# A change to a kernel

A Trainium2 kernel in raw Bass for eight cores. Each change is traced through the code before it is run; then its result is given, and at the end why.

## The inputs

The reference program's inputs, by name, type and shape, before any split over the cores:

~~~text
x: float32 [8, 256, 1024]
itok_B_0_23: int32 [8]
itok_B_2_6: int32 [8]
itok_B_4_50: int32 [8]
itok_B_3_7: int32 [8]
L0_cond_W: float32 [1024, 1024]
L0_cond_b: float32 [1024]
L0_cond_lora_As: float32 [32, 1024, 16]
L0_cond_lora_Bs: float32 [32, 16, 1024]
L1_cond_W_gate: float32 [2752, 1024]
L1_cond_W_up: float32 [2752, 1024]
L1_cond_W_down: float32 [1024, 2752]
L1_cond_A_gate: float32 [1, 16, 16, 1024]
L1_cond_B_gate: float32 [1, 16, 2752, 16]
L1_cond_A_up: float32 [1, 16, 16, 1024]
L1_cond_B_up: float32 [1, 16, 2752, 16]
L1_cond_A_down: float32 [1, 16, 16, 2752]
L1_cond_B_down: float32 [1, 16, 1024, 16]
L2_cond_A: float32 [64, 1024, 16]
L2_cond_B: float32 [64, 16, 1024]
L3_cond_A: float32 [8, 1024, 16]
L3_cond_B: float32 [8, 16, 1024]
~~~

## The kernel

This version passes the check below.

~~~python
from contextlib import ExitStack
import numpy as np
import concourse.bass as bass
from concourse import mybir
ALU = mybir.AluOpType
ACT = mybir.ActivationFunctionType
F32 = mybir.dt.float32
F32R = mybir.dt.float32r
I32 = mybir.dt.int32
CORES = 8
P = 128
TB, H, F, RANK = 256, 1024, 2752, 16
KH = H // P
FULL = F // P
TAIL = F - FULL * P
NF = FULL + 1
GRP = 4 * RANK
N_L0, N_L1, N_L2, N_L3 = 32, 16, 64, 8
SCALE0, SCALE1 = 2.0, 0.5
assert 2 * TAIL == P and 2 * GRP == P
BLK = KH
UNIT = BLK * P
U_GU = KH
U_TAIL = U_GU + 2 * FULL
U_DT = U_TAIL + 1
U_DN = U_DT + 1
N_UNITS = U_DN + KH * FULL // BLK
assert KH * FULL % BLK == 0 and U_TAIL % 2 == 0
N_LOADS = (N_UNITS + 1) // 2
EARLY = 3
RAWS = 3
RING = 4
G_A0, G_B0, G_AGU, G_BGU, G_AD, G_UA2, G_V, G_BD, G_UR, G_S23, N_GATHERS = range(11)
BGU_PARTS = 4
BGU_COLS = F // BGU_PARTS
assert F % BGU_PARTS == 0
F_A0, F_B0, F_AGU, F_AD, F_A2V, F_BD, F_UR, F_UV, F_S23 = 1, 2, 3, 5, 8, 10, 11, 12, 13
F_BGU = [4, 6, 7, 9]
X_PARTS = [(0, 1), (1, 3), (3, 5), (5, 8)]
W_PARTS = [(0, 0, 2), (0, 2, 4), (0, 4, 6), (0, 6, 8), (1, 0, 4), (1, 4, 8), (2, 0, 8), (3, 0, 8)]
OUT_DVE = [(0, 1), (1, 2), (2, 4)]
OUT_ACT = [(4, 5), (5, 6), (6, 8)]
OUT_ORDER = [0, 4, 1, 5, 2, 3, 6, 7]
assert W_PARTS[-1][0] + 1 <= RING
T_0, T_GU, T_D, T_UV = range(1, 5)
def split_count(u):
    if u <= W_PARTS[-1][0]:
        return sum(w <= u for w, _, _ in W_PARTS)
    return len(W_PARTS) + u - W_PARTS[-1][0]
def part_of(parts, k):
    return [k < b for _, b in parts].index(True)
def ring_index(u):
    return u if u < U_DT else u - 1
def group_count(f, up):
    return KH + 2 * f + (2 if up and f < FULL else 1)
def down_count(m):
    return KH + 2 * FULL + 1 + m + 1
def down_unit(m):
    return U_DN + ((FIRST_TAIL_AT if m == 0 else (m + 1) * FULL - 1) // BLK)
FIRST_TAIL_AT = FULL + 8
TAIL_HI_AT = {1: 19, 2: 9, 3: 10, 4: 9, 5: 10, 6: 9}
FOLD_AT = 9
FOLD_A_AT = 15
N_ZEROED = 8
FIRST_ADD = 2
WARM_UP = 14
WIDE = range(KH - 1)
HIDDEN_LAG = 2
def bgu_part(f):
    return min(((f + 1) * P - 1) // BGU_COLS, BGU_PARTS - 1)
def adapted_layers(nc, x, bias_mask, ids_rule, weights, last_weights, a0, b0, agu, bgu, ad, ua2, v, bd, ur, s23,
                   out):
    with ExitStack() as ctx:
        def sb(name, shape, dt):
            return ctx.enter_context(nc.sbuf_tensor(name, shape, dt))
        def sem(name):
            return ctx.enter_context(nc.semaphore(name))
        x_both = sb("x_both", [P, KH, 2, TB], F32R)
        x1_both = sb("x1_both", [P, KH, 2, TB], F32R)
        act_both = sb("act_both", [P, FULL, 2, TB], F32R)
        xhi, x1hi, acthi = (t[:, :, 0, :] for t in (x_both, x1_both, act_both))
        xlo, x1lo, actlo = (t[:, :, 1, :] for t in (x_both, x1_both, act_both))
        tail_act = sb("tail_act", [P, TB], F32R)
        tail_rows = sb("tail_rows", [P, TB], F32R)
        whi = sb("whi", [P, RING, UNIT], F32R)
        wlo = sb("wlo", [P, RING, UNIT], F32R)
        dt_hi = sb("dt_hi", [P, UNIT], F32R)
        dt_lo = sb("dt_lo", [P, UNIT], F32R)
        raw = sb("raw", [P, RAWS, 2 * UNIT], F32)
        res = sb("res", [P, KH, TB], F32)
        a0_raw = sb("a0_raw", [P, KH * RANK], F32)
        agu_raw = sb("agu_raw", [P, KH * 2 * RANK], F32)
        ad_raw = sb("ad_raw", [P, NF * RANK], F32)
        ua2_raw = sb("ua2_raw", [P, 2 * KH * RANK], F32)
        v_raw = sb("v_raw", [P, KH * RANK], F32)
        b_raw = sb("b_raw", [P, H], F32)
        bgu_raw = sb("bgu_raw", [P, F], F32)
        a_first = sb("a_first", [P, KH, P], F32R)
        agu_f = sb("agu_f", [P, KH, P], F32R)
        ad_f = sb("ad_f", [P, NF, P], F32R)
        b_first = sb("b_first", [P, H], F32R)
        bgu_f = sb("bgu_f", [P, NF * P], F32R)
        fold_low = sb("fold_low", [P, RANK], F32)
        fold_sum = sb("fold_sum", [GRP, RANK], F32)
        fold_hi = sb("fold_hi", [GRP, RANK], F32R)
        fold_rows = sb("fold_rows", [P, RANK], F32R)
        r0 = sb("r0", [P, TB], F32R)
        r_gate = sb("r_gate", [P, TB], F32R)
        r_up = sb("r_up", [P, TB], F32R)
        r_gu = sb("r_gu", [P, TB], F32R)
        r_uv = sb("r_uv", [P, TB], F32R)
        rows_sum = sb("rows_sum", [P, TB], F32)
        rows_hi = sb("rows_hi", [P, TB], F32R)
        gate_act = sb("gate_act", [P, 2, TB], F32)
        hidden = sb("hidden", [P, 2, TB], F32)
        bias_mask_sb = sb("bias_mask_sb", [P, KH + 2], F32)
        bias_sb, mask_sb = bias_mask_sb[:, 0:KH], bias_mask_sb[:, KH:KH + 2]
        warm = sb("warm", [P, 1], F32)
        warm_w = sb("warm_w", [P, P], F32R)
        unit_matrix = sb("unit_matrix", [P, P], F32R)
        warm_x = sb("warm_x", [P, TB], F32R)
        ids_rule_sb = sb("ids_rule_sb", [P, 3, N_GATHERS], I32)
        row_of = sb("row_of", [P, N_GATHERS], I32)
        bgu_rows = sb("bgu_rows", [P, BGU_PARTS], I32)
        bgu_rule = sb("bgu_rule", [P, 2, BGU_PARTS], I32)
        acc = [ctx.enter_context(nc.psum_tensor(f"acc{i}", [P, 2 * TB], F32)) for i in range(4)]
        proj = [ctx.enter_context(nc.psum_tensor(f"proj{i}", [P, 2 * TB], F32)) for i in range(4)]
        out_bank = {0: acc[0], 4: acc[1], 1: acc[2], 5: acc[3], 2: proj[1], 6: proj[2]}
        t0, tgu, td = proj[0], proj[1], proj[2]
        tuv = proj[0][:, 0:TB]
        fold_low_ps, fold_ps = proj[3][0:GRP - RANK, RANK:2 * RANK], proj[3][0:GRP, 0:RANK]
        fold_a_ps = proj[1][:, 0:KH * RANK]
        ids_in = sem("ids_in")
        bias_mask_in = sem("bias_mask_in")
        x_in = [sem(f"x_in{k}") for k in range(len(X_PARTS))]
        first_in = [sem(f"first_in{n}") for n in range(len(W_PARTS) + 2)]
        raw_in = [sem(f"raw_in{s}") for s in range(RAWS)]
        scaled_ids = sem("scaled_ids")
        bgu_ruled = sem("bgu_ruled")
        rows_known = sem("rows_known")
        gathered_bgu = [sem(f"gathered_bgu{n}") for n in range(BGU_PARTS)]
        gathered = [sem(f"gathered{g}") for g in range(N_GATHERS)]
        factor_hi = sem("factor_hi")
        factor_done = sem("factor_done")
        zeroed = sem("zeroed")
        warm_set = sem("warm_set")
        warm_zeroed = sem("warm_zeroed")
        hi_done = sem("hi_done")
        split_done = sem("split_done")
        unit_used = sem("unit_used")
        x_hi = sem("x_hi")
        x_split = sem("x_split")
        x1_part = sem("x1_part")
        x1_done = sem("x1_done")
        x1_hi = sem("x1_hi")
        x1_split = sem("x1_split")
        x2_part = sem("x2_part")
        x2_done = sem("x2_done")
        x2_hi = sem("x2_hi")
        x2_split = sem("x2_split")
        t_full = sem("t_full")
        t_low = sem("t_low")
        t_whole = sem("t_whole")
        t_rounded = sem("t_rounded")
        rows_ready = sem("rows_ready")
        group_done = sem("group_done")
        gate_low = sem("gate_low")
        gate_whole = sem("gate_whole")
        up_low = sem("up_low")
        up_whole = sem("up_whole")
        silu_done = sem("silu_done")
        prod_done = sem("prod_done")
        act_hi = sem("act_hi")
        act_split = sem("act_split")
        fold_full = sem("fold_full")
        fold_copied = sem("fold_copied")
        fold_added = sem("fold_added")
        fold_rounded = sem("fold_rounded")
        fold_ready = sem("fold_ready")
        v_folded = sem("v_folded")
        x4_sum = sem("x4_sum")
        x4_done = sem("x4_done")
        x4_copied = sem("x4_copied")
        unit_made = sem("unit_made")
        out_done = sem("out_done")
        block = ctx.enter_context(nc.Block())
        def copies(factor, g):
            return factor[:, :, g:g + 3 * RANK].rearrange("p k (g r) -> p k g r", g=3)
        def by_tile(t):
            return t.rearrange("p (k r) -> p k r", r=RANK)
        def agu_src(part):
            return by_tile(agu_raw[:, part * KH * RANK:(part + 1) * KH * RANK])
        u_src, a2_src = (by_tile(ua2_raw[:, n * KH * RANK:(n + 1) * KH * RANK]) for n in range(2))
        def bgu_cuts(n):
            lo, hi = n * BGU_COLS, (n + 1) * BGU_COLS
            full = min(hi, FULL * P)
            cuts = [(slice(0, P), bgu_f[:, lo:full], bgu_raw[:, lo:full])]
            if hi > full:
                cuts.append((slice(0, GRP), bgu_f[0:GRP, full:hi], bgu_raw[0:GRP, full:hi]))
                cuts.append((slice(GRP, P), bgu_f[GRP:P, full + TAIL:hi + TAIL], bgu_raw[GRP:P, full:hi]))
            return cuts
        def raw_unit(u):
            return raw[:, (u // 2) % RAWS, (u % 2) * UNIT:(u % 2 + 1) * UNIT]
        @block.sync
        def _(sp):
            def load_x(n):
                k = slice(*X_PARTS[n])
                sp.dma_start(res[:, k, :], x[:, k, :]).then_inc(x_in[n], 16)
            for n, (u, a, b) in enumerate(W_PARTS):
                c = slice(a * P, b * P)
                sp.dma_start(raw_unit(u)[:, c], weights[u // 2][:, u % 2 * UNIT + a * P:u % 2 * UNIT + b * P]
                             ).then_inc(first_in[n], 16)
                if n == 0:
                    load_x(0)
                if n + 1 < len(X_PARTS):
                    load_x(n + 1)
            sp.wait_ge(x_split, len(X_PARTS))
            for u in range(2 * EARLY - 2, 2 * EARLY):
                sp.dma_start(raw_unit(u), weights[u // 2][:, u % 2 * UNIT:(u % 2 + 1) * UNIT]
                             ).then_inc(first_in[len(W_PARTS) + u % 2], 16)
            for q in range(EARLY, N_LOADS):
                s = q % RAWS
                if q >= RAWS:
                    sp.wait_ge(split_done, split_count(2 * (q - RAWS) + 1))
                if 2 * q + 1 < N_UNITS:
                    sp.dma_start(raw[:, s, :], weights[q]).then_inc(raw_in[s], 16)
                else:
                    sp.dma_start(raw[:, s, 0:UNIT], last_weights).then_inc(raw_in[s], 16)
            def store(a, b):
                sp.dma_start(out[:, a:b, :], res[:, a:b, :]).then_inc(out_done, 16)
            sp.wait_ge(x4_done, 2)
            store(0, 2)
            sp.wait_ge(x4_copied, 2)
            store(4, 6)
            sp.wait_ge(x4_done, 3)
            store(2, 4)
            sp.wait_ge(out_done, 16 * 4)
        @block.gpsimd
        def _(pool):
            def gather(g, dst, table):
                rows = dst.shape[0]
                pool.indirect_dma_start(
                    out=dst, out_offset=None, in_=table,
                    in_offset=bass.IndirectOffsetOnAxis(ap=row_of[0:rows, g:g + 1], axis=0)).then_inc(gathered[g], 16)
            def gather_bgu(n):
                pool.indirect_dma_start(
                    out=bgu_raw[:, n * BGU_COLS:(n + 1) * BGU_COLS], out_offset=None,
                    in_=bgu.rearrange("r (n c) -> (r n) c", n=BGU_PARTS),
                    in_offset=bass.IndirectOffsetOnAxis(ap=bgu_rows[:, n:n + 1], axis=0)
                    ).then_inc(gathered_bgu[n], 16)
            pool.dma_start(ids_rule_sb[:], ids_rule).then_inc(ids_in, 16)
            pool.dma_start(bias_mask_sb[:], bias_mask).then_inc(bias_mask_in, 16)
            nc.gpsimd.memset(bgu_rule[:, 0, :], BGU_PARTS).then_inc(bgu_ruled, 1)
            for n in range(BGU_PARTS):
                nc.gpsimd.memset(bgu_rule[:, 1, n:n + 1], n).then_inc(bgu_ruled, 1)
            for t in (a_first[:, :, GRP:P], b_first[:], r_gate[:], r_up[:], bgu_f[:, FULL * P:NF * P], fold_rows[:],
                      fold_low[:], ad_f[:, :, 0:GRP]):
                nc.gpsimd.memset(t.bitcast(F32), 0.0).then_inc(zeroed, 1)
            pool.wait_ge(warm_zeroed, 1)
            nc.gpsimd.affine_select(unit_matrix[:], warm_w[:].bitcast(F32), [[-1, P]], ALU.not_equal,
                                    1.0, base=0, channel_multiplier=1).then_inc(unit_made, 1)
            pool.wait_ge(rows_known, 1)
            gather(G_A0, a0_raw[:], a0)
            gather(G_B0, b_raw[0:GRP], b0)
            gather(G_AGU, agu_raw[:], agu)
            pool.wait_ge(split_done, split_count(4))
            pool.wait_ge(rows_known, 2)
            gather_bgu(0)
            pool.wait_ge(x1_split, 2)
            gather(G_AD, ad_raw[:], ad)
            pool.wait_ge(act_split, 1)
            gather_bgu(1)
            gather(G_BD, b_raw[:], bd)
            pool.wait_ge(act_split, 3)
            gather_bgu(2)
            gather(G_UA2, ua2_raw[:], ua2)
            gather(G_V, v_raw[:], v)
            pool.wait_ge(act_split, 6)
            gather_bgu(3)
            pool.wait_ge(factor_done, F_BGU[-1])
            gather(G_UR, bgu_raw[:, H:2 * H], ur)
            gather(G_S23, bgu_raw[:, 0:H], s23)
        @block.scalar
        def _(act):
            def rounded(dst, src, scale=1.0):
                return nc.scalar.activation(dst, src, ACT.Copy, scale=scale)
            def a_hi(dst, src, scale=1.0):
                n = src.shape[1]
                return rounded(dst, src.unsqueeze(2).to_broadcast([P, n, 3, RANK]), scale)
            def a0_hi():
                act.wait_ge(gathered[G_A0], 16)
                a_hi(copies(a_first, 0), by_tile(a0_raw[:]), SCALE0).then_inc(factor_hi, 1)
            def b0_hi():
                act.wait_ge(zeroed, N_ZEROED)
                act.wait_ge(gathered[G_B0], 16)
                rounded(b_first[0:GRP], b_raw[0:GRP]).then_inc(factor_hi, 1)
            def agu_hi():
                act.wait_ge(gathered[G_AGU], 16)
                a_hi(copies(agu_f, 0), agu_src(0), SCALE1)
                a_hi(copies(agu_f, GRP), agu_src(1), SCALE1).then_inc(factor_hi, 1)
            def bgu_hi(n):
                act.wait_ge(gathered_bgu[n], 16)
                for _, dst, src in bgu_cuts(n):
                    ins = rounded(dst, src)
                ins.then_inc(factor_hi, 1)
            def ad_hi():
                act.wait_ge(gathered[G_AD], 16)
                a_hi(copies(ad_f, GRP), by_tile(ad_raw[:]), SCALE1).then_inc(factor_hi, 1)
            def a2v_hi():
                act.wait_ge(gathered[G_UA2], 16)
                act.wait_ge(gathered[G_V], 16)
                act.wait_ge(t_full, T_0)
                a_hi(copies(a_first, 0), a2_src)
                a_hi(copies(a_first, GRP), by_tile(v_raw[:])).then_inc(factor_hi, 1)
            def fold_parts():
                act.wait_ge(fold_full, 1)
                nc.scalar.activation(fold_low[0:GRP - RANK], fold_low_ps, ACT.Copy).then_inc(fold_copied, 1)
                act.wait_ge(fold_added, 1)
                rounded(fold_hi[:], fold_sum[:]).then_inc(fold_rounded, 1)
            def ur_hi():
                act.wait_ge(gathered[G_UR], 16)
                act.wait_ge(group_done, KH)
                rounded(b_first[:], bgu_raw[:, H:2 * H]).then_inc(factor_hi, 1)
            def uv_hi():
                act.wait_ge(v_folded, 1)
                a_hi(copies(a_first, 0), u_src)
                a_hi(copies(a_first, GRP), by_tile(v_raw[:])).then_inc(factor_hi, 1)
            def bd_hi():
                act.wait_ge(gathered[G_BD], 16)
                rounded(dt_lo[GRP:P], b_raw[GRP:P]).then_inc(factor_hi, 1)
            def s23_hi():
                act.wait_ge(gathered[G_S23], 16)
                act.wait_ge(fold_full, 2)
                rounded(b_first[:], bgu_raw[:, 0:H]).then_inc(factor_hi, 1)
            between = {0: ad_hi, 2: lambda: bgu_hi(1), 6: lambda: bgu_hi(2), 7: a2v_hi, 10: fold_parts,
                       11: lambda: bgu_hi(3), 12: bd_hi, 13: ur_hi, 16: uv_hi, 17: s23_hi}
            def unit_hi(u):
                if u >= N_UNITS:
                    return
                s, q = (u // 2) % RAWS, u // 2
                if q < EARLY:
                    act.wait_ge(first_in[len(W_PARTS) + u % 2], 16)
                else:
                    act.wait_ge(raw_in[s], 16 * (q // RAWS))
                if u == U_DT:
                    dst = dt_hi[:]
                else:
                    r = ring_index(u)
                    if r >= RING:
                        act.wait_ge(unit_used, r - RING + 1)
                    dst = whi[:, r % RING, :]
                rounded(dst, raw_unit(u)).then_inc(hi_done, 1)
            def first_hi(n):
                u, a, b = W_PARTS[n]
                c = slice(a * P, b * P)
                act.wait_ge(first_in[n], 16)
                rounded(whi[:, u, c], raw_unit(u)[:, c]).then_inc(hi_done, 1)
            def round_rows(t, n, rows=slice(0, P)):
                act.wait_ge(t_full, n)
                if n > T_0:
                    act.wait_ge(rows_ready, n - 1)
                if n < T_UV:
                    nc.scalar.activation(rows_sum[rows], t[rows, TB:2 * TB], ACT.Copy).then_inc(t_low, 1)
                    act.wait_ge(t_whole, n)
                    t = rows_sum
                rounded(rows_hi[rows], t[rows]).then_inc(t_rounded, 1)
            def x1_round(m):
                act.wait_ge(x1_done, m + 1)
                rounded(x1hi[:, m, :], res[:, m, :]).then_inc(x1_hi, 1)
            def x2_round(m):
                act.wait_ge(x2_done, m + 1)
                rounded(xhi[:, m, :], res[:, m, :]).then_inc(x2_hi, 1)
            def gate_low_terms(f):
                act.wait_ge(group_done, group_count(f, False))
                if f >= 2:
                    act.wait_ge(prod_done, f - 1)
                nc.scalar.activation(gate_act[:, f % 2, :], acc[2 * (f % 2)][:, TB:2 * TB], ACT.Copy
                                     ).then_inc(gate_low, 1)
            def up_low_terms(f):
                act.wait_ge(group_done, group_count(f, True))
                if f >= 2:
                    act.wait_ge(act_split, f - 1)
                nc.scalar.activation(hidden[:, f % 2, :], acc[2 * (f % 2) + 1][:, TB:2 * TB], ACT.Copy
                                     ).then_inc(up_low, 1)
            def silu(f):
                if f < FULL:
                    act.wait_ge(gate_whole, f + 1)
                    gate = gate_act[:, f % 2, :]
                    nc.scalar.activation(gate, gate, ACT.Silu).then_inc(silu_done, 1)
                else:
                    act.wait_ge(group_done, group_count(f, False))
                    act.wait_ge(prod_done, f - 1)
                    nc.scalar.activation(gate_act[0:TAIL, f % 2, :], acc[2 * (f % 2)][0:TAIL, 0:TB], ACT.Silu
                                         ).then_inc(silu_done, 1)
            def hidden_hi(f):
                act.wait_ge(prod_done, f + 1)
                if f < FULL:
                    rounded(acthi[:, f, :], hidden[:, f % 2, :]).then_inc(act_hi, 1)
                else:
                    rounded(tail_act[0:TAIL, :], hidden[0:TAIL, f % 2, :]).then_inc(act_hi, 1)
                    rounded(tail_rows[0:TAIL, :], hidden[0:TAIL, f % 2, :]).then_inc(act_hi, 1)
            act.wait_ge(warm_set, 1)
            nc.scalar.activation(warm[:], warm[:], ACT.Silu)
            def first_x_hi(n):
                k = slice(*X_PARTS[n])
                act.wait_ge(x_in[n], 16)
                rounded(xhi[:, k, :], res[:, k, :]).then_inc(x_hi, 1)
            for n in range(len(W_PARTS)):
                first_hi(n)
                if n == 0:
                    first_x_hi(0)
                if n + 1 < len(X_PARTS):
                    first_x_hi(n + 1)
                if W_PARTS[n][0] == 2:
                    a0_hi()
            b0_hi()
            round_rows(t0, T_0)
            for m in range(KH):
                if m < KH - 1:
                    unit_hi(m + RING)
                if m == 3:
                    agu_hi()
                x1_round(m)
            unit_hi(KH - 1 + RING)
            bgu_hi(0)
            round_rows(tgu, T_GU)
            for f in range(FULL):
                if f == 0:
                    unit_hi(KH + RING)
                gate_low_terms(f)
                if f:
                    unit_hi(KH + RING + 2 * f)
                silu(f)
                up_low_terms(f)
                unit_hi(KH + RING + 2 * f + 1)
                hidden_hi(f)
                if f in between:
                    between[f]()
            unit_hi(U_DN + 2)
            silu(FULL)
            unit_hi(U_DN + 3)
            hidden_hi(FULL)
            unit_hi(U_DN + 4)
            unit_hi(U_DN + 5)
            round_rows(td, T_D, slice(GRP, P))
            m = 0
            for u in range(U_DN + 6, N_UNITS + RING):
                while m < KH and down_unit(m) + RING == u:
                    x2_round(m)
                    m += 1
                unit_hi(u)
            round_rows(tuv, T_UV)
            for n, (a, b) in enumerate(OUT_ACT):
                act.wait_ge(x4_sum, OUT_ORDER.index(b - 1) + 1)
                nc.scalar.activation(res[:, a:b, :].rearrange("p k n -> p (k n)"), out_bank[a][:, 0:(b - a) * TB],
                                     ACT.Copy).then_inc(x4_copied, 1)
            a, b = OUT_ACT[-1]
            act.wait_ge(x4_copied, len(OUT_ACT))
            act.dma_start(out[:, a:b, :], res[:, a:b, :]).then_inc(out_done, 16)
        @block.vector
        def _(dve):
            def low(dst, src, hi):
                return nc.vector.tensor_tensor(dst, src, hi.bitcast(F32), ALU.subtract)
            def a_lo(dst, src, scale=1.0):
                return nc.vector.scalar_tensor_tensor(dst[:, :, 3 * RANK:GRP], src, scale,
                                                      dst[:, :, 0:RANK].bitcast(F32), ALU.mult, ALU.subtract)
            def b_lo(rows, dst, src):
                return nc.vector.scalar_tensor_tensor(dst, dst.bitcast(F32), mask_sb[rows, 1:2], src, ALU.mult, ALU.add)
            def a0_lo():
                dve.wait_ge(factor_hi, F_A0)
                a_lo(a_first[:, :, 0:GRP], by_tile(a0_raw[:]), SCALE0).then_inc(factor_done, 1)
            def b0_lo():
                dve.wait_ge(factor_hi, F_B0)
                b_lo(slice(0, GRP), b_first[0:GRP], b_raw[0:GRP]).then_inc(factor_done, 1)
            def agu_lo():
                dve.wait_ge(factor_hi, F_AGU)
                a_lo(agu_f[:, :, 0:GRP], agu_src(0), SCALE1)
                a_lo(agu_f[:, :, GRP:P], agu_src(1), SCALE1).then_inc(factor_done, 1)
            def bgu_lo(n):
                dve.wait_ge(factor_hi, F_BGU[n])
                for cut in bgu_cuts(n):
                    ins = b_lo(*cut)
                ins.then_inc(factor_done, 1)
            def ad_lo():
                dve.wait_ge(factor_hi, F_AD)
                a_lo(ad_f[:, :, GRP:P], by_tile(ad_raw[:]), SCALE1).then_inc(factor_done, 1)
            def a2v_lo():
                dve.wait_ge(factor_hi, F_A2V)
                a_lo(a_first[:, :, 0:GRP], a2_src)
                a_lo(a_first[:, :, GRP:P], by_tile(v_raw[:])).then_inc(factor_done, 1)
            def fold_parts():
                dve.wait_ge(fold_copied, 1)
                nc.vector.tensor_tensor(fold_sum[:], fold_ps, fold_low[0:GRP], ALU.add).then_inc(fold_added, 1)
                dve.wait_ge(fold_rounded, 1)
                nc.vector.scalar_tensor_tensor(fold_rows[0:GRP], fold_hi[:].bitcast(F32), mask_sb[0:GRP, 0:1],
                                               fold_sum[:], ALU.mult, ALU.add).then_inc(fold_ready, 1)
            def ur_lo():
                dve.wait_ge(factor_hi, F_UR)
                b_lo(slice(0, P), b_first[:], bgu_raw[:, H:2 * H]).then_inc(factor_done, 1)
            def uv_lo():
                dve.wait_ge(fold_full, 2)
                nc.vector.tensor_tensor(v_raw[:], fold_a_ps, v_raw[:], ALU.add).then_inc(v_folded, 1)
                dve.wait_ge(factor_hi, F_UV)
                a_lo(a_first[:, :, 0:GRP], u_src)
                a_lo(a_first[:, :, GRP:P], by_tile(v_raw[:])).then_inc(factor_done, 1)
            def bd_lo():
                dve.wait_ge(factor_hi, F_BD)
                b_lo(slice(GRP, P), dt_lo[GRP:P], b_raw[GRP:P]).then_inc(factor_done, 1)
            def s23_lo():
                dve.wait_ge(factor_hi, F_S23)
                b_lo(slice(0, P), b_first[:], bgu_raw[:, 0:H]).then_inc(factor_done, 1)
            between = {0: ad_lo, 2: lambda: bgu_lo(1), 6: lambda: bgu_lo(2), 7: a2v_lo, 10: fold_parts,
                       11: lambda: bgu_lo(3), 12: bd_lo, 13: ur_lo, 16: uv_lo, 17: s23_lo}
            def unit_lo(u):
                if u >= N_UNITS:
                    return
                dve.wait_ge(hi_done, split_count(u))
                if u == U_DT:
                    ins = low(dt_lo[0:TAIL], raw_unit(u)[0:TAIL], dt_hi[0:TAIL])
                else:
                    r = ring_index(u) % RING
                    ins = low(wlo[:, r, :], raw_unit(u), whi[:, r, :])
                ins.then_inc(split_done, 1)
            def first_lo(n):
                u, a, b = W_PARTS[n]
                c = slice(a * P, b * P)
                dve.wait_ge(hi_done, n + 1)
                low(wlo[:, u, c], raw_unit(u)[:, c], whi[:, u, c]).then_inc(split_done, 1)
            def sum_rows(t, n, rows=slice(0, P)):
                dve.wait_ge(t_low, n)
                nc.vector.tensor_tensor(rows_sum[rows], t[rows, 0:TB], rows_sum[rows], ALU.add).then_inc(t_whole, 1)
            def rows_of(dst, t, rows=slice(0, P)):
                return nc.vector.scalar_tensor_tensor(dst[rows], rows_hi[rows].bitcast(F32), mask_sb[rows, 0:1],
                                                      t[rows], ALU.mult, ALU.add)
            def x1(m):
                dve.wait_ge(group_done, m + 1)
                done = x1_part if m in WIDE else x1_done
                nc.vector.scalar_tensor_tensor(res[:, m, :], acc[m % 4][:, 0:TB], bias_sb[:, m:m + 1], res[:, m, :],
                                               ALU.add, ALU.add).then_inc(done, 1)
                if m in WIDE:
                    dve.wait_ge(x1_part, m + 1)
                    nc.vector.tensor_tensor(res[:, m, :], acc[m % 4][:, TB:2 * TB], res[:, m, :], ALU.add
                                            ).then_inc(x1_done, 1)
            def x1_low(m):
                dve.wait_ge(x1_hi, m + 1)
                low(x1lo[:, m, :], res[:, m, :], x1hi[:, m, :]).then_inc(x1_split, 1)
            def x2(m):
                dve.wait_ge(group_done, down_count(m))
                done = x2_part if m in WIDE else x2_done
                nc.vector.tensor_tensor(res[:, m, :], acc[m % 4][:, 0:TB], res[:, m, :], ALU.add).then_inc(done, 1)
                if m in WIDE:
                    dve.wait_ge(x2_part, m + 1)
                    nc.vector.tensor_tensor(res[:, m, :], acc[m % 4][:, TB:2 * TB], res[:, m, :], ALU.add
                                            ).then_inc(x2_done, 1)
            def x2_low(m):
                dve.wait_ge(x2_hi, m + 1)
                low(xlo[:, m, :], res[:, m, :], xhi[:, m, :]).then_inc(x2_split, 1)
            def add_high(f, up):
                dve.wait_ge(up_low if up else gate_low, f + 1)
                dst = (hidden if up else gate_act)[:, f % 2, :]
                nc.vector.tensor_tensor(dst, acc[2 * (f % 2) + up][:, 0:TB], dst, ALU.add
                                        ).then_inc(up_whole if up else gate_whole, 1)
            def product(f):
                dve.wait_ge(silu_done, f + 1)
                if f < FULL:
                    dve.wait_ge(up_whole, f + 1)
                    nc.vector.tensor_tensor(hidden[:, f % 2, :], gate_act[:, f % 2, :], hidden[:, f % 2, :],
                                            ALU.mult).then_inc(prod_done, 1)
                else:
                    dve.wait_ge(act_hi, f - 1)
                    nc.vector.tensor_tensor(hidden[0:TAIL, f % 2, :], gate_act[0:TAIL, f % 2, :],
                                            acc[2 * (f % 2)][TAIL:P, 0:TB], ALU.mult).then_inc(prod_done, 1)
            def hidden_lo(f):
                dve.wait_ge(act_hi, f + 1)
                if f < FULL:
                    low(actlo[:, f, :], hidden[:, f % 2, :], acthi[:, f, :]).then_inc(act_split, 1)
                else:
                    low(tail_act[TAIL:P, :], hidden[0:TAIL, f % 2, :], tail_act[0:TAIL, :]).then_inc(act_split, 1)
            nc.vector.memset(warm[:], 0.0).then_inc(warm_set, 1)
            for t in (warm_w, warm_x):
                nc.vector.memset(t[:].bitcast(F32), 0.0).then_inc(warm_zeroed, 1)
            def first_x_lo(n):
                k = slice(*X_PARTS[n])
                dve.wait_ge(x_hi, n + 1)
                low(xlo[:, k, :], res[:, k, :], xhi[:, k, :]).then_inc(x_split, 1)
            def find_rows():
                dve.wait_ge(ids_in, 16)
                nc.vector.tensor_tensor(row_of[:], ids_rule_sb[:, 0, :], ids_rule_sb[:, 1, :], ALU.mult
                                        ).then_inc(scaled_ids, 1)
                dve.wait_ge(scaled_ids, 1)
                nc.vector.tensor_tensor(row_of[:], row_of[:], ids_rule_sb[:, 2, :], ALU.add).then_inc(rows_known, 1)
                dve.wait_ge(rows_known, 1)
                dve.wait_ge(bgu_ruled, 1 + BGU_PARTS)
                nc.vector.tensor_tensor(bgu_rows[:], row_of[:, G_BGU:G_BGU + 1].to_broadcast([P, BGU_PARTS]),
                                        bgu_rule[:, 0, :], ALU.mult).then_inc(scaled_ids, 1)
                dve.wait_ge(scaled_ids, 2)
                nc.vector.tensor_tensor(bgu_rows[:], bgu_rows[:], bgu_rule[:, 1, :], ALU.add).then_inc(rows_known, 1)
            for n in range(len(W_PARTS)):
                first_lo(n)
                if n == 0:
                    first_x_lo(0)
                    find_rows()
                if n + 1 < len(X_PARTS):
                    first_x_lo(n + 1)
                if W_PARTS[n][0] == 2:
                    a0_lo()
            dve.wait_ge(bias_mask_in, 16)
            dve.wait_ge(zeroed, N_ZEROED)
            b0_lo()
            sum_rows(t0, T_0)
            dve.wait_ge(t_rounded, T_0)
            rows_of(r0, rows_sum).then_inc(rows_ready, 1)
            for m in range(KH):
                x1(m)
                if m < KH - 1:
                    unit_lo(m + RING)
                if m == 3:
                    agu_lo()
                x1_low(m)
            unit_lo(KH - 1 + RING)
            bgu_lo(0)
            sum_rows(tgu, T_GU)
            dve.wait_ge(t_rounded, T_GU)
            rows_of(r_gate, rows_sum, slice(0, GRP))
            rows_of(r_up, rows_sum, slice(GRP, P))
            rows_of(r_gu, rows_sum).then_inc(rows_ready, 1)
            for f in range(FULL):
                if f == 0:
                    unit_lo(KH + RING)
                add_high(f, False)
                if f:
                    unit_lo(KH + RING + 2 * f)
                add_high(f, True)
                product(f)
                unit_lo(KH + RING + 2 * f + 1)
                hidden_lo(f)
                if f in between:
                    between[f]()
            unit_lo(U_DN + 2)
            product(FULL)
            unit_lo(U_DN + 3)
            hidden_lo(FULL)
            unit_lo(U_DN + 4)
            unit_lo(U_DN + 5)
            sum_rows(td, T_D, slice(GRP, P))
            dve.wait_ge(t_rounded, T_D)
            rows_of(tail_rows, rows_sum, slice(GRP, P)).then_inc(rows_ready, 1)
            m = 0
            for u in range(U_DN + 6, N_UNITS + RING):
                while m < KH and down_unit(m) + RING == u:
                    x2(m)
                    x2_low(m)
                    m += 1
                unit_lo(u)
            dve.wait_ge(t_rounded, T_UV)
            rows_of(r_uv, tuv).then_inc(rows_ready, 1)
            for a, b in OUT_DVE:
                dve.wait_ge(x4_sum, OUT_ORDER.index(b - 1) + 1)
                y = res[:, a:b, :].rearrange("p k n -> p (k n)")
                nc.vector.tensor_tensor(y, out_bank[a][:, 0:(b - a) * TB], y, ALU.add).then_inc(x4_done, 1)
        @block.tensor
        def _(pe):
            def mm(dst, stationary, moving, start=False, stop=False):
                return pe.matmul(dst, stationary, moving, start=start, stop=stop)
            def unit_ready(u):
                pe.wait_ge(split_done, split_count(u))
            def thrice(dst, u, j, hi, lo, start):
                r, c = ring_index(u) % RING, slice(j * P, (j + 1) * P)
                mm(dst, whi[:, r, c], hi, start)
                mm(dst, whi[:, r, c], lo)
                ins = mm(dst, wlo[:, r, c], hi)
                if j == BLK - 1:
                    ins.then_inc(unit_used, 1)
            def wide(dst, u, j, both, start):
                r, c = ring_index(u) % RING, slice(j * P, (j + 1) * P)
                mm(dst, whi[:, r, c], both.rearrange("p s n -> p (s n)"), start)
                ins = mm(dst[:, 0:TB], wlo[:, r, c], both[:, 0, :])
                if j == BLK - 1:
                    ins.then_inc(unit_used, 1)
            def project(t, factor, both, start, stop):
                return mm(t[:], factor, both.rearrange("p s n -> p (s n)"), start, stop)
            def bank(g):
                return acc[g % 4][:, 0:TB]
            def tile(m):
                return slice(m * P, (m + 1) * P)
            def add_b0(m):
                mm(bank(m), b_first[:, tile(m)], r0[:], stop=True).then_inc(group_done, 1)
            pe.wait_ge(warm_zeroed, 2)
            for _ in range(WARM_UP):
                mm(tgu[:, 0:TB], warm_w[:], warm_x[:], True, True)
            for m in range(KH):
                if m >= 4:
                    pe.wait_ge(x1_done, m - 3)
                if m >= RING:
                    unit_ready(m)
                for k in range(KH):
                    if m < RING:
                        pe.wait_ge(split_done, sum((u, a) <= (m, k) for u, a, _ in W_PARTS))
                    if m == 0:
                        pe.wait_ge(x_split, part_of(X_PARTS, k) + 1)
                    if m in WIDE:
                        wide(acc[m % 4][:], m, k, x_both[:, k], k == 0)
                    else:
                        thrice(bank(m), m, k, xhi[:, k, :], xlo[:, k, :], k == 0)
                if m == 1:
                    pe.wait_ge(factor_done, F_A0)
                    pe.wait_ge(zeroed, N_ZEROED)
                    for k in range(KH):
                        ins = project(t0, a_first[:, k, :], x_both[:, k], k == 0, k == KH - 1)
                    ins.then_inc(t_full, 1)
                if m == FIRST_ADD:
                    pe.wait_ge(factor_done, F_B0)
                    pe.wait_ge(rows_ready, T_0)
                    for late in range(FIRST_ADD):
                        add_b0(late)
                if m >= FIRST_ADD:
                    add_b0(m)
            def gu_block(f, up, k):
                g = 2 * f + up
                if f < FULL:
                    wide(acc[g % 4][:], U_GU + g, k, x1_both[:, k], k == 0)
                else:
                    thrice(bank(g), U_GU + g, k, x1hi[:, k, :], x1lo[:, k, :], k == 0)
            def add_gu(f, up):
                pe.wait_ge(factor_done, F_BGU[bgu_part(f)])
                rows = r_gu if f == FULL else r_up if up else r_gate
                mm(bank(2 * f + up), bgu_f[:, tile(f)], rows[:], stop=True).then_inc(group_done, 1)
            def project_gu(k):
                return project(tgu, agu_f[:, k, :], x1_both[:, k], k == 0, k == KH - 1)
            def project_hidden(f):
                pe.wait_ge(act_split, f + 1)
                if f < FULL:
                    project(td, ad_f[:, f, :], act_both[:, f], f == 0, False)
                else:
                    mm(td[:, 0:TB], ad_f[:, f, :], tail_act[:], stop=True).then_inc(t_full, 1)
            pe.wait_ge(factor_done, F_AGU)
            for k in range(KH):
                pe.wait_ge(x1_split, k + 1)
                ins = project_gu(k)
                if k == KH - 1:
                    ins.then_inc(t_full, 1)
                for up in range(2):
                    if k == 0:
                        unit_ready(U_GU + up)
                    gu_block(0, up, k)
            for f in range(1, NF):
                for up in range(2 if f < FULL else 1):
                    if f >= 2:
                        pe.wait_ge(up_whole if up else gate_whole, f - 1)
                    unit_ready(U_GU + 2 * f + up)
                    for k in range(KH):
                        gu_block(f, up, k)
                    if f == 1 and not up:
                        pe.wait_ge(rows_ready, T_GU)
                        add_gu(0, 0)
                        add_gu(0, 1)
                    add_gu(f, up)
                    if f >= HIDDEN_LAG and not up:
                        if f == HIDDEN_LAG:
                            pe.wait_ge(factor_done, F_AD)
                        project_hidden(f - HIDDEN_LAG)
                if f == FOLD_AT:
                    pe.wait_ge(factor_done, F_A2V)
                    for k in range(KH):
                        ins = mm(proj[3][:, 0:2 * RANK], a_first[:, k, :], a_first[:, k, P - 2 * RANK:P], k == 0,
                                 k == KH - 1)
                    ins.then_inc(fold_full, 1)
                if f == FOLD_A_AT:
                    pe.wait_ge(factor_done, F_UR)
                    pe.wait_ge(fold_ready, 1)
                    for k in range(KH):
                        ins = mm(fold_a_ps[:, k * RANK:(k + 1) * RANK], b_first[:, tile(k)], fold_rows[:], True, True)
                    ins.then_inc(fold_full, 1)
            def add_tail_hi(m):
                mm(bank(m), dt_hi[:, tile(m)], tail_act[:])
            def add_tail_lo(m):
                if m == 0:
                    pe.wait_ge(rows_ready, T_D)
                    pe.wait_ge(factor_done, F_BD)
                mm(bank(m), dt_lo[:, tile(m)], tail_rows[:], stop=True).then_inc(group_done, 1)
            def project_uv(m):
                pe.wait_ge(x2_split, m + 1)
                mm(tuv, a_first[:, m, :], xhi[:, m, :], m == 0)
                return mm(tuv, a_first[:, m, :], xlo[:, m, :], False, m == KH - 1)
            bank_read = [(gate_whole, NF - 1), (up_whole, NF - 1), (prod_done, NF), (up_whole, NF - 2)]
            for m in range(KH):
                if m < 4:
                    pe.wait_ge(*bank_read[m])
                else:
                    pe.wait_ge(x2_done, m - 3)
                for f in range(FULL):
                    i = m * FULL + f
                    u, j = U_DN + i // BLK, i % BLK
                    if j == 0:
                        unit_ready(u)
                    if m == 0 and f >= NF - HIDDEN_LAG:
                        pe.wait_ge(act_split, f + 1)
                    if m in WIDE:
                        wide(acc[m % 4][:], u, j, act_both[:, f], f == 0)
                    else:
                        thrice(bank(m), u, j, acthi[:, f, :], actlo[:, f, :], f == 0)
                    if i == FULL // 2:
                        project_hidden(FULL - 1)
                    if i == FULL - 3:
                        project_hidden(FULL)
                    if i == FIRST_TAIL_AT:
                        add_tail_hi(0)
                        add_tail_lo(0)
                    if f == TAIL_HI_AT.get(m):
                        add_tail_hi(m)
                if m:
                    if m not in TAIL_HI_AT:
                        add_tail_hi(m)
                    add_tail_lo(m)
            pe.wait_ge(factor_done, F_UV)
            for m in range(KH):
                ins = project_uv(m)
            ins.then_inc(t_full, 1)
            def x4_bank(m):
                first = m if m in out_bank else m - 1
                return out_bank[first][:, (m - first) * TB:(m - first + 1) * TB]
            pe.wait_ge(unit_made, 1)
            for a, b in OUT_ACT:
                whole = out_bank[a][:, 0:(b - a) * TB].rearrange("p (k n) -> p k n", n=TB)
                mm(whole, unit_matrix[:], xhi[:, a:b, :], True)
                mm(whole, unit_matrix[:], xlo[:, a:b, :])
            pe.wait_ge(factor_done, F_S23)
            pe.wait_ge(rows_ready, T_UV)
            for m in OUT_ORDER:
                mm(x4_bank(m), b_first[:, tile(m)], r_uv[:], m < OUT_ACT[0][0], m != OUT_ACT[-1][0]).then_inc(x4_sum, 1)
def kernel(**inputs):
    import concourse.bacc as bacc
    from concourse.bass_utils import run_bass_kernel_spmd
    a = {k: np.ascontiguousarray(v) for k, v in inputs.items()}
    def tiles(w):
        k, m = w.shape
        return w.reshape(k // P, P, m // P, P).transpose(2, 1, 0, 3).reshape(m // P, P, k)
    def factor(w):
        n, k, r = w.shape
        return w.reshape(n, k // P, P, r).transpose(0, 2, 1, 3).reshape(n * P, k // P * r)
    def rows(w):
        return w.reshape(-1, w.shape[-1])
    gate, up, down = a["L1_cond_W_gate"].T, a["L1_cond_W_up"].T, a["L1_cond_W_down"].T
    cut = FULL * P
    gu = np.stack([tiles(gate[:, :cut]), tiles(up[:, :cut])], axis=1).reshape(2 * FULL, P, UNIT)
    shared = tiles(np.concatenate([gate[:, cut:], up[:, cut:]], axis=1))
    down_tail = np.concatenate([down[cut:], down[cut:]])[None]
    down_full = tiles(down[:cut]).reshape(KH, P, FULL, P).transpose(0, 2, 1, 3).reshape(-1, BLK, P, P)
    down_full = down_full.transpose(0, 2, 1, 3).reshape(-1, P, UNIT)
    units = np.concatenate([tiles(a["L0_cond_W"].T), gu, shared, down_tail, down_full])
    pairs = N_UNITS // 2
    weights = units[:2 * pairs].reshape(pairs, 2, P, UNIT).transpose(0, 2, 1, 3).reshape(pairs, P, 2 * UNIT)
    adt = a["L1_cond_A_down"][0].transpose(0, 2, 1)
    shared_inputs = {
        "weights": weights,
        "last_weights": units[-1],
        "a0": factor(a["L0_cond_lora_As"]),
        "b0": rows(a["L0_cond_lora_Bs"]),
        "agu": np.concatenate([factor(a["L1_cond_A_gate"][0].transpose(0, 2, 1)),
                               factor(a["L1_cond_A_up"][0].transpose(0, 2, 1))], axis=1),
        "bgu": np.concatenate([rows(a["L1_cond_B_gate"][0].transpose(0, 2, 1)),
                               rows(a["L1_cond_B_up"][0].transpose(0, 2, 1))]),
        "ad": factor(np.concatenate([adt, adt[:, cut:]], axis=1)),
        "ua2": np.concatenate([factor(a["L2_cond_B"].transpose(0, 2, 1)), factor(a["L2_cond_A"])], axis=1),
        "v": factor(a["L3_cond_B"].transpose(0, 2, 1)),
        "bd": rows(a["L1_cond_B_down"][0].transpose(0, 2, 1)),
        "ur": rows(a["L2_cond_B"]),
        "s23": np.concatenate([rows(a["L2_cond_A"].transpose(0, 2, 1)), rows(a["L3_cond_A"].transpose(0, 2, 1))]),
    }
    part = np.arange(P)
    copy = part % GRP // RANK
    mask = np.stack([np.where(copy == 1, -1.0, 0.0), np.where(copy == 2, -1.0, 0.0)], axis=1).astype(np.float32)
    upper = part >= GRP
    rule = np.zeros((P, 2, N_GATHERS), np.int32)
    for g in range(N_GATHERS):
        by_rank = g in (G_B0, G_BGU, G_BD, G_UR, G_S23)
        rule[:, 0, g] = RANK if by_rank else P
        rule[:, 1, g] = part % RANK if by_rank else part
    rule[upper, 1, G_BGU] += N_L1 * RANK
    rule[upper, 1, G_S23] += N_L2 * RANK
    shared_inputs["bias_mask"] = np.concatenate([a["L0_cond_b"].reshape(KH, P).T, mask], axis=1)
    e0, e1, e2, e3 = (a[n] for n in ("itok_B_0_23", "itok_B_2_6", "itok_B_4_50", "itok_B_3_7"))
    maps = []
    for c in range(CORES):
        ids = np.zeros((P, N_GATHERS), np.int32)
        for g, e in ((G_A0, e0), (G_B0, e0), (G_AGU, e1), (G_BGU, e1), (G_AD, e1), (G_UA2, e2), (G_V, e3), (G_BD, e1),
                     (G_UR, e2)):
            ids[:, g] = e[c]
        ids[:, G_S23] = np.where(upper, e3[c], e2[c])
        maps.append({"x": a["x"][c].reshape(TB, KH, P).transpose(2, 1, 0),
                     "ids_rule": np.concatenate([ids[:, None], rule], axis=1), **shared_inputs})
    maps = [{f"in_{n}": np.ascontiguousarray(v) for n, v in m.items()} for m in maps]
    nc = bacc.Bacc("TRN2", target_bir_lowering=False, num_devices=CORES, dynamic_dma_scratch_size=4096)
    names = ("x", "bias_mask", "ids_rule", "weights", "last_weights", "a0", "b0", "agu", "bgu", "ad", "ua2",
             "v", "bd", "ur", "s23")
    args = []
    for name in names:
        v = maps[0][f"in_{name}"]
        args.append(nc.dram_tensor(f"in_{name}", v.shape, mybir.dt.from_np(v.dtype), kind="ExternalInput").ap())
    out = nc.dram_tensor("out_y", (P, KH, TB), F32, kind="ExternalOutput").ap()
    adapted_layers(nc, *args, out)
    got = run_bass_kernel_spmd(nc, maps, core_ids=list(range(CORES))).results
    return np.stack([got[c]["out_y"].transpose(2, 1, 0).reshape(TB, H) for c in range(CORES)])
~~~

## The check

Each version is built for the chip and then run in the instruction-level simulator with its race detector on. The run must end, and the outputs must be finite and agree with the reference within bounds. A version can fail by a data race, a semaphore race, a deadlock, NaN or inf, wrong values, a read of memory that it has not written, or a refusal by the build. The simulator fills memory that was never written with NaN and refuses most reads of bytes that still belong to an earlier tile.

## Change 1, to the kernel above

~~~diff
--- before.py
+++ after.py
@@ -63,7 +63,8 @@
 FOLD_A_AT = 15
 N_ZEROED = 8
 FIRST_ADD = 2
-WARM_UP = 14
+WARM_UP = 18
+WARM_BASE, WARM_STEP = 99, 365
 WIDE = range(KH - 1)
 HIDDEN_LAG = 2
 def bgu_part(f):
@@ -144,7 +145,7 @@
         factor_done = sem("factor_done")
         zeroed = sem("zeroed")
         warm_set = sem("warm_set")
-        warm_zeroed = sem("warm_zeroed")
+        warm_made = sem("warm_made")
         hi_done = sem("hi_done")
         split_done = sem("split_done")
         unit_used = sem("unit_used")
@@ -228,13 +229,14 @@
                     sp.dma_start(raw[:, s, 0:UNIT], last_weights).then_inc(raw_in[s], 16)
             def store(a, b):
                 sp.dma_start(out[:, a:b, :], res[:, a:b, :]).then_inc(out_done, 16)
-            sp.wait_ge(x4_done, 2)
-            store(0, 2)
-            sp.wait_ge(x4_copied, 2)
-            store(4, 6)
+            for n in range(2):
+                sp.wait_ge(x4_done, n + 1)
+                store(*OUT_DVE[n])
+                sp.wait_ge(x4_copied, n + 1)
+                store(*OUT_ACT[n])
             sp.wait_ge(x4_done, 3)
-            store(2, 4)
-            sp.wait_ge(out_done, 16 * 4)
+            store(*OUT_DVE[2])
+            sp.wait_ge(out_done, 16 * 6)
         @block.gpsimd
         def _(pool):
             def gather(g, dst, table):
@@ -248,6 +250,9 @@
                     in_=bgu.rearrange("r (n c) -> (r n) c", n=BGU_PARTS),
                     in_offset=bass.IndirectOffsetOnAxis(ap=bgu_rows[:, n:n + 1], axis=0)
                     ).then_inc(gathered_bgu[n], 16)
+            for t in (warm_w, warm_x):
+                nc.gpsimd.iota(t[:], [[-WARM_STEP, t.shape[1]]], base=WARM_BASE, channel_multiplier=WARM_STEP,
+                               allow_small_or_imprecise_dtypes=True).then_inc(warm_made, 1)
             pool.dma_start(ids_rule_sb[:], ids_rule).then_inc(ids_in, 16)
             pool.dma_start(bias_mask_sb[:], bias_mask).then_inc(bias_mask_in, 16)
             nc.gpsimd.memset(bgu_rule[:, 0, :], BGU_PARTS).then_inc(bgu_ruled, 1)
@@ -256,8 +261,8 @@
             for t in (a_first[:, :, GRP:P], b_first[:], r_gate[:], r_up[:], bgu_f[:, FULL * P:NF * P], fold_rows[:],
                       fold_low[:], ad_f[:, :, 0:GRP]):
                 nc.gpsimd.memset(t.bitcast(F32), 0.0).then_inc(zeroed, 1)
-            pool.wait_ge(warm_zeroed, 1)
-            nc.gpsimd.affine_select(unit_matrix[:], warm_w[:].bitcast(F32), [[-1, P]], ALU.not_equal,
+            pool.wait_ge(zeroed, 3)
+            nc.gpsimd.affine_select(unit_matrix[:], r_gate[:, 0:P].bitcast(F32), [[-1, P]], ALU.not_equal,
                                     1.0, base=0, channel_multiplier=1).then_inc(unit_made, 1)
             pool.wait_ge(rows_known, 1)
             gather(G_A0, a0_raw[:], a0)
@@ -577,8 +582,6 @@
                 else:
                     low(tail_act[TAIL:P, :], hidden[0:TAIL, f % 2, :], tail_act[0:TAIL, :]).then_inc(act_split, 1)
             nc.vector.memset(warm[:], 0.0).then_inc(warm_set, 1)
-            for t in (warm_w, warm_x):
-                nc.vector.memset(t[:].bitcast(F32), 0.0).then_inc(warm_zeroed, 1)
             def first_x_lo(n):
                 k = slice(*X_PARTS[n])
                 dve.wait_ge(x_hi, n + 1)
@@ -621,6 +624,7 @@
             bgu_lo(0)
             sum_rows(tgu, T_GU)
             dve.wait_ge(t_rounded, T_GU)
+            dve.wait_ge(unit_made, 1)
             rows_of(r_gate, rows_sum, slice(0, GRP))
             rows_of(r_up, rows_sum, slice(GRP, P))
             rows_of(r_gu, rows_sum).then_inc(rows_ready, 1)
@@ -685,7 +689,7 @@
                 return slice(m * P, (m + 1) * P)
             def add_b0(m):
                 mm(bank(m), b_first[:, tile(m)], r0[:], stop=True).then_inc(group_done, 1)
-            pe.wait_ge(warm_zeroed, 2)
+            pe.wait_ge(warm_made, 2)
             for _ in range(WARM_UP):
                 mm(tgu[:, 0:TB], warm_w[:], warm_x[:], True, True)
             for m in range(KH):
~~~

### Trace

1. The diff, hunk by hunk.
   - `WARM_UP` goes from 14 to 18, and `WARM_BASE, WARM_STEP = 99, 365` are new.
   - The semaphore `warm_zeroed` becomes `warm_made`.
   - The SP tail makes five stores instead of three, and the last wait becomes `16 * 6`.
   - Pool gains two `iota` writes into `warm_w` [128,128] and `warm_x` [128,256], both F32R.
   - `affine_select` now waits `zeroed, 3` and reads `r_gate[:, 0:P]` instead of `warm_w`.
   - The two DVE memsets of the warm tiles are gone.
   - DVE gains `wait_ge(unit_made, 1)` before the `rows_of(r_gate, ...)` group.
   - PE waits `warm_made, 2`.

2. Warm tiles: who writes them before PE reads? The loop `for t in (warm_w, warm_x)` opens Pool's stream, and each `iota` does `.then_inc(warm_made, 1)`. The count reaches 2 only after both have completed. PE's `pe.wait_ge(warm_made, 2)` stands before the first `mm(tgu[:, 0:TB], warm_w[:], warm_x[:], True, True)`. Only Pool increments the semaphore, so 2 cannot be met by anything else. No use of the name `warm_zeroed` remains: its declaration, both increments and both waits are all in the diff.

3. Operand legality of the iota. The Trainium skill's GPSIMD page names GPSIMD as the engine for `iota`, and the output is in SBUF. The patterns are `[[-365, 128]]` and `[[-365, 256]]`, with 99 at partition 0, column 0. The largest value is 99 + 365*127 = 46454 and the smallest is 99 - 365*255 = -92976. Both are below 2^24, so they are exact in fp32. The output dtype is a 4-byte float, and `allow_small_or_imprecise_dtypes=True` is passed for that case. Both tiles are declared F32R and written whole under that dtype, without a bitcast. `affine_select` already writes the F32R tile `unit_matrix[:]` on the same engine. The skill does not state an output-dtype rule for `iota`, so a small build risk is left here.

4. Could the warm results do harm? One output sums 128 products, each at most about 46454 * 92976 = 4.3e9, so its magnitude stays below about 6e11, which is finite in fp32. The destination is `proj[1][:, 0:256]`. The first real use is `project_gu(0)`, with `start = k == 0` over all 512 columns. By the PSUM page that matmul clears the bank's written-bits over all four quadrants and overwrites. Eighteen matmuls with start set, instead of fourteen, leave the same state. No engine reads proj[1] before `sum_rows`/`round_rows(tgu, T_GU)`, which follow `t_full`. Nothing of the warm values survives.

5. `affine_select` source: does `zeroed >= 3` mean that r_gate is zero? The memset tuple is a_first[GRP:P], b_first, r_gate, r_up, bgu tail, fold_rows, fold_low, ad_f. The third is r_gate. Only these Pool memsets increment `zeroed`, and Pool's queue is strict FIFO. Could a later memset's increment supply the 3 early? The GPSIMD page says an instruction completes only when all eight cores are done. Each core takes its work in order, so memset 4 cannot finish on all cores before memset 3 has. Thus 3 implies r_gate is written. The wait also covers the page's warning about consecutive Pool instructions, and each core reads its own partitions anyway.

6. Value of `unit_matrix`. The input `r_gate[:, 0:P].bitcast(F32)` is [128,128] of zeros, as `warm_w` was. The condition p - i != 0 keeps 0, and the diagonal takes 1.0. Same identity. Had it still read `warm_w`, the nonzero ramp would have spoiled it; the new operand avoids that.

7. Who overwrites r_gate while Pool may be reading it? The only later write is `rows_of(r_gate, rows_sum, slice(0, GRP))` on DVE. It now follows `dve.wait_ge(unit_made, 1)`, which `affine_select` raises at completion. The earlier `dve.wait_ge(zeroed, N_ZEROED)` still orders the memset before it. PE's `add_gu` reads r_gate after `rows_ready, T_GU`. The write-after-read question is closed by the new wait.

8. Can the new wait loop? `affine_select` needs only `zeroed` 3, raised by Pool's own earlier memsets. Before it Pool has iotas, two DMA issues and memsets, with no wait on DVE or PE. The first Pool wait on another engine, `rows_known, 1`, comes after it. DVE therefore reaches its wait with a producer that depends on nothing of DVE's. PE's start now depends on Pool's first two instructions, which wait for nothing.

9. Waits removed with the DVE memsets: only the increments of `warm_zeroed`. `warm_set` keeps its own memset of `warm`. DVE's next operation, `first_lo(0)`, has its own wait on `hi_done`, and nothing relied on the memsets for order.

10. Stores, by hand.
   - n=0: `x4_done >= 1` covers res 0:1, then `x4_copied >= 1` covers res 4:5.
   - n=1: `x4_done >= 2` covers 1:2, then `x4_copied >= 2` covers 5:6.
   - Last: `x4_done >= 3` covers 2:4.

   DVE writes in OUT_DVE order and ACT in OUT_ACT order, each incrementing once per slice, so each count names its slice. A store of 0:1 may overlap DVE writing 1:2, but the bytes are disjoint. ACT stores 6:8 after `x4_copied` 3. The slices 0,1,2-3,4,5,6-7 cover all eight tiles.

11. The final count: five SP stores and one ACT store, 16 each, make 96 = `16 * 6`. The full sum is needed, so no partial completion of one DMA can stand in for another. The blocking order cannot stall, since neither DVE nor ACT waits on SP in the tail.

12. Space: no tile is added and the semaphore count is unchanged.

13. Weighing. The riskiest new access is `affine_select` reading r_gate, which DVE later rewrites; `dve.wait_ge(unit_made, 1)` closes that. The store counts add up, and the warm ramp stays finite and is overwritten. What remains is a builder objection to the F32R `iota`, which nothing printed supports. The forecast is that the version should pass.

Verdict before the run: it passes the check (chance of passing: 91 in 100).

### Result

The version passed the check. It also gave the right result on a Trainium2 chip.

## Why change 1 passed

A near version failed with a data race:

~~~text
RaceCondition: Single-core race (core 0)
WRITE(r_gate) without proper synchronization with prior op READ(r_gate) which is Pool instruction #23, but this WRITE is only synchronized with Pool instructions through #22.
Prior Instruction I-166 :  PL TensorScalarAffineSelect out=[dt.float32r@unit_matrix_set:[[128, 128], [1, 128]]] in=[R[Pool_val_1065353216_167], dt.float32@r_gate_set:[[256, 128], [1, 128]]] base=0 pattern=[[-1, 128]] channel_multiplier=1 compare_op=AluOpType.not_equal fill_value=nan  update:S[unit_made]++1
[cut]
~~~

From that version to this one:

~~~diff
--- before.py
+++ after.py
@@ -625,4 +625,5 @@
             sum_rows(tgu, T_GU)
             dve.wait_ge(t_rounded, T_GU)
+            dve.wait_ge(unit_made, 1)
             rows_of(r_gate, rows_sum, slice(0, GRP))
             rows_of(r_up, rows_sum, slice(GRP, P))
~~~

The easiest break is the new source of the identity matrix. `affine_select` now reads `r_gate[:, 0:P]`, and DVE later overwrites rows of that buffer with `rows_of(r_gate, rows_sum, slice(0, GRP))`. Before the change it read `warm_w`, which nothing rewrote, so that read needed no later protection.

The near version differs by one line, `dve.wait_ge(unit_made, 1)`. Without it the detector names the pair: DVE's WRITE of `r_gate` against Pool instruction #23, the TensorScalarAffineSelect, when the write is ordered only through #22. DVE's earlier `dve.wait_ge(zeroed, N_ZEROED)` covers Pool's memsets, which precede the select, and likely accounts for #22. The select raises `unit_made`, and in this kernel it is the wait on that semaphore that tells DVE that the read is over.

The rule, from the message and the code: a write on one engine must be ordered after the earlier reader itself, here by a wait on the semaphore that the reader raises; a count from an earlier instruction on that queue is not enough. On Pool's side, `pool.wait_ge(zeroed, 3)` orders the third memset, that of `r_gate`, before the read. The near version on a chip: not run.

The trace in hindsight. The forecast was right. Step 7 decided it: it asked who overwrites `r_gate` while Pool may be reading it, and closed that with `dve.wait_ge(unit_made, 1)`, the very line whose absence made the near version race.

Recounted: iota extremes 46454 and -92976, a sum below 6e11, `r_gate` third among the memsets, five SP stores and one ACT store making 96. 

The result settles step 3's doubt: the builder accepts `iota` into F32R tiles. It also bears out step 8's conclusion that the new wait does not loop. No step rested on left-out lines.

To carry over. When an instruction's source is moved to a buffer that another engine later rewrites, check that the rewriter is ordered after that reading instruction itself, as here by a wait on a semaphore that it raises, not only after the writes before it.
